# A change to a kernel

A Trainium2 kernel in raw Bass for eight cores. Each change is traced through the code before it is run; then its result is given, and at the end why.

## The inputs

From the reference program:

~~~python
kernel_name = 'mk_seq_preln_d1_jaxref_2048_64ff3f'
~~~

The reference program's inputs, by name, type and shape, before any split over the cores:

~~~text
L0_attn_x: float32 [2, 4096, 2048]
L0_attn_Wqkv: float32 [2048, 6144]
L0_attn_bqkv: float32 [6144]
L0_attn_Wout: float32 [2048, 2048]
L0_attn_bout: float32 [2048]
L0_attn_slopes: float32 [16]
L0_ffn_w_gate: float32 [2048, 8]
L0_ffn_wi_0: float32 [8, 2048, 1024]
L0_ffn_wi_1: float32 [8, 2048, 1024]
L0_ffn_wo: float32 [8, 1024, 2048]
~~~

## The kernel

This version passes the check below. Parts that the changes do not touch are left out, as marked.

~~~python
import contextlib
import numpy as np
import ml_dtypes
import concourse.bass as bass
import concourse.mybir as mybir
from concourse.bass_utils import run_bass_kernel_spmd
F32 = mybir.dt.float32
BF16 = mybir.dt.bfloat16
U32 = mybir.dt.uint32
AF = mybir.ActivationFunctionType
ALU = mybir.AluOpType
P = 128
NT = 8
NPT = 24
NTT = NPT + NT
H = 16
NPAIR = 8
C = 2048
NCH = 16
NE = 8
M = 1024
NHC = 8
KB = 1024
KiB = 1024
NB = 23
NW = 10
NW2 = 4
NCONV = (NE - 1) * NW
BIG = 20000
NCR = 8 + 8 + 64 + 64 + NB + NB + 1 + 1 + 1 + NW
def build_program():
    nc = bass.Bass("TRN2", target_bir_lowering=False)
    stack = contextlib.ExitStack()
    def dram(name, shape, dtype, kind):
        return nc.dram_tensor(name, shape, dtype, kind=kind).ap()
    d_x = dram("xs", [KB, C], F32, "ExternalInput")
    d_xp = dram("xp", [NPT * P, C], F32, "ExternalInput")
    d_wkv = dram("wkv_im", [NPAIR, P, NCH * 512], F32, "ExternalInput")
    d_wq = dram("wq_im", [NPAIR, P, NCH * 256], F32, "ExternalInput")
    d_bkv = dram("bkv_im", [NPAIR, 512], F32, "ExternalInput")
    d_bq = dram("bq_im", [P, H], F32, "ExternalInput")
    d_wout = dram("wout", [C, C], F32, "ExternalInput")
    d_bout = dram("bout", [1, C], F32, "ExternalInput")
    d_slopes = dram("slopes", [1, H], F32, "ExternalInput")
    d_wg = dram("wg_im", [P, NCH * NE], F32, "ExternalInput")
    d_wffn = dram("wffn_im", [NE * NW * P, 2 * C], F32, "ExternalInput")
    d_sq = dram("c_sq", [P, 4 * P], BF16, "ExternalInput")
    d_pts = dram("c_pts", [P, 2 * (NPT + 1)], F32, "ExternalInput")
    d_wo32 = dram("wo32_im", [NE * NW2 * P, C], F32, "ExternalInput")
    d_tri = dram("c_tri2", [P, 2 * P], BF16, "ExternalInput")
    d_rt = dram("c_rt", [P, NCR], F32, "ExternalInput")
    d_zero = dram("c_zero", [P, C], F32, "ExternalInput")
    d_minit = dram("c_minit", [NE * KB + NB * P, 2], F32, "ExternalInput")
    d_y = dram("y", [KB + P, C], F32, "ExternalOutput")
    d_xn = dram("xnd", [KB + P, C], BF16, "Internal")
    d_meta = dram("metad", [NE * KB + NB * P, 2], F32, "Internal")
    d_wb = dram("wbd", [NCONV * P, 2 * C], BF16, "Internal")
    d_aT = dram("aTd", [NPAIR, P, 2 * KB], BF16, "Internal")
    B = 18 * KiB
    def at(name, shape, dtype, off):
        return nc.alloc_sbuf_tensor_at(name, shape, dtype, offset=B + off)
    s_xT = at("s_xT", [P, NTT * C], BF16, 0)
    s_wkv = at("s_wkv", [P, 2 * NCH * 512], BF16, 128 * KiB)
    s_wq = at("s_wq", [P, NCH * 256], BF16, 160 * KiB)
    s_aT = at("s_aT", [P, 2 * KB], BF16, 168 * KiB)
    s_xh0 = at("s_xh0", [P, C], BF16, 172 * KiB)
    s_xh1 = at("s_xh1", [P, C], BF16, 168 * KiB)
    s_xi01 = at("s_xi01", [P, 2 * C], F32, 144 * KiB)
    s_xi2 = at("s_xi2", [P, C], F32, 120 * KiB)
    s_wgf = at("s_wgf", [P, NCH * NE], F32, 160 * KiB)
    o = 176 * KiB
    def nxt(name, shape, dtype):
        nonlocal o
        h = at(name, shape, dtype, o)
        o += (int(np.prod(shape[1:])) * (2 if dtype == BF16 else 4) + 31) // 32 * 32
        return h
    s_qT = nxt("s_qT", [P, 2 * KB], BF16)
# ... lines 78 to 90 left out
    NKV = 6
    o_kv = o
    s_kv = nxt("s_kv", [P, NKV * 512], BF16)
    NKP = 4
# ... lines 95 to 108 left out
    s_xr0 = at("s_xr0", [P, C], F32, 152 * KiB)
    s_xr1 = at("s_xr1", [P, C], F32, 176 * KiB)
    s_xr2 = at("s_xr2", [P, C], F32, 144 * KiB)
    s_bout = at("s_bout", [P, C], F32, 160 * KiB)
    s_xn0 = at("s_xn0", [P, C], BF16, 172 * KiB)
    s_xn1 = at("s_xn1", [P, C], BF16, 92 * KiB)
    s_x2T = at("s_x2T", [P, 2 * C], BF16, o_kv)
    s_tri2 = at("s_tri2", [P, 2 * P], BF16, o_dec)
    s_rt = at("s_rt", [P, NCR], F32, o_bkv)
    r = o_bkv + KiB
    def nxr(name, shape, dtype):
        nonlocal r
        h = at(name, shape, dtype, r)
        r += (int(np.prod(shape[1:])) * (2 if dtype == BF16 else 4) + 31) // 32 * 32
        return h
    s_lgt = nxr("s_lgt", [P, NE], F32)
    s_max8 = nxr("s_max8", [P, NE], F32)
    s_idx8 = nxr("s_idx8", [P, NE], U32)
    s_idxf = nxr("s_idxf", [P, 2], F32)
    s_dx = nxr("s_dx", [P, 1], F32)
    s_den = nxr("s_den", [P, 1], F32)
    s_oh = nxr("s_oh", [P, 2 * NE], F32)
    s_ohs = nxr("s_ohs", [P, NE], BF16)
    s_rk = nxr("s_rk", [P, NE], F32)
    s_ohr = nxr("s_ohr", [P, 2 * NE], F32)
    s_pos = nxr("s_pos", [P, 2 * 2], U32)
    s_posf = nxr("s_posf", [P, 2], F32)
    s_meta = nxr("s_meta", [P, 2 * 4], F32)
    s_carry = nxr("s_carry", [P, NE], F32)
    s_cnt = nxr("s_cnt", [P, NE], F32)
    assert r <= o_bkv + 2 * KiB, r - o_bkv
    s_wo = at("s_wo", [P, 4 * 2 * C], BF16, 0)
    s_xg = at("s_xg", [P, 3 * C], BF16, 32 * KiB)
    s_xgT = at("s_xgT", [P, 2 * C], BF16, 44 * KiB)
    s_silu = at("s_silu", [P, 2 * KB], BF16, 52 * KiB)
    s_inter = at("s_inter", [P, 2 * KB], BF16, 56 * KiB)
    s_inT = at("s_inT", [P, 2 * KB], BF16, 60 * KiB)
    s_yb = at("s_yb", [P, 2 * C], F32, 64 * KiB)
    s_wi = at("s_wi", [P, 8 * 2 * C], BF16, 96 * KiB)
    r = 80 * KiB
    s_t64 = nxr("s_t64", [P, 64], F32)
    s_u64 = nxr("s_u64", [P, 64], F32)
    s_nb = nxr("s_nb", [P, NE], F32)
    s_end = nxr("s_end", [P, NE], F32)
    s_ge = nxr("s_ge", [P, NB * NE], F32)
    s_gn = nxr("s_gn", [P, NB * NE], F32)
    s_eb = nxr("s_eb", [P, NB + 1], F32)
    s_off = nxr("s_off", [P, NB], F32)
    s_row = nxr("s_row", [P, NB], F32)
    s_midx = nxr("s_midx", [P, NB], U32)
    s_chg = nxr("s_chg", [P, NB], F32)
    s_wr = nxr("s_wr", [P, NB], F32)
    s_widx = nxr("s_widx", [P, NB * NW], U32)
    s_wr2 = nxr("s_wr2", [P, NB], F32)
    s_widx2 = nxr("s_widx2", [P, NB * NW2], U32)
    s_mt = nxr("s_mt", [P, NB * 2], F32)
    assert r <= 92 * KiB, r
    q = 0
    def rtcols(n):
        nonlocal q
        q += n
        return s_rt[:, q - n:q]
    c_iota8, c_e1024, c_thr, c_pre = rtcols(8), rtcols(8), rtcols(64), rtcols(64)
    c_b, c_bp, c_p, c_pw, c_pw2, c_w128 = rtcols(NB), rtcols(NB), rtcols(1), rtcols(1), rtcols(1), rtcols(NW)
    def xr(tt):
        return (s_xr0, s_xr1, s_xr2)[tt % 3]
    def xn(tt):
        return s_xn1 if tt % 2 else s_xn0
    def piece(c):
        if c < 8:
            return s_wi[:, c * 2 * C:(c + 1) * 2 * C]
        if c < NW:
            return s_wo[:, (c - 8) * 2 * C:(c - 7) * 2 * C]
        return s_wo[:, (c - 6) * C:(c - 5) * C]
# ... lines 183 to 186 left out
    pbs = [stack.enter_context(nc.psum_tensor(f"pb{i}", [P, 512], F32)) for i in range(8)]
    def pbank(i, n=512):
        return pbs[i].ap()[:, 0:n]
    def pbankb(i, n):
        return pbs[i].ap().bitcast(BF16)[:, 0:n]
    def sem(name):
        return stack.enter_context(nc.semaphore(name))
    def semn(name, n=2):
        return [sem(name + str(i)) for i in range(n)]
    d_const, d_wkvl, d_wql, d_bkvl = sem("d_const"), semn("d_wkvl"), sem("d_wql"), sem("d_bkvl")
    d_xl, d_aTo, d_aTl, d_wo2l = semn("d_xl", 3), sem("d_aTo"), sem("d_aTl"), semn("d_wo2l", 16)
    d_boutl, d_xrl, d_x1o, d_xno = sem("d_boutl"), semn("d_xrl", 3), semn("d_x1o", 3), semn("d_xno")
    d_init, d_initp, d_rtl, d_cv, d_ms = sem("d_init"), sem("d_initp"), sem("d_rtl"), semn("d_cv"), semn("d_ms")
    d_mt, d_xg, d_w, d_sc = semn("d_mt", 4), semn("d_xg", 3), semn("d_w", NW + NW2), sem("d_sc")
    a_neg, a_con, a_dec, a_qrow, a_std, a_ln, a_te = (sem(n) for n in ("a_neg", "a_con", "a_dec", "a_qrow", "a_std", "a_ln", "a_te"))
    a_kp, a_kt, a_o, a_q = sem("a_kp"), sem("a_kt"), sem("a_o"), sem("a_q")
    a_dx, a_xt, a_sl, a_y = sem("a_dx"), sem("a_xt"), sem("a_sl"), sem("a_y")
    v_own, v_set, v_rs, v_dec = sem("v_own"), sem("v_set"), sem("v_rs"), sem("v_dec")
    v_agg, v_nmr, v_te, v_kv, v_s, v_sbf = (sem(n) for n in ("v_agg", "v_nmr", "v_te", "v_kv", "v_s", "v_sbf"))
    v_scm, v_qd, v_res, v_mx, v_oh, v_pos = (sem(n) for n in ("v_scm", "v_qd", "v_res", "v_mx", "v_oh", "v_pos"))
    v_midx, v_widx, v_xt, v_in, v_it, v_y = (sem(n) for n in ("v_midx", "v_widx", "v_xt", "v_in", "v_it", "v_y"))
    p_tp, p_kv, p_su, p_q, p_kt, p_sc, p_o = (sem(n) for n in ("p_tp", "p_kv", "p_su", "p_q", "p_kt", "p_sc", "p_o"))
    p_op, p_g, p_rk = sem("p_op"), sem("p_g"), sem("p_rk")
    p_xt, p_f1, p_it, p_f2 = sem("p_xt"), sem("p_f1"), sem("p_it"), sem("p_f2")
    g_xb = sem("g_xb")
    def xbuf(n):
        return n % 3 if n <= 26 else (n - 27) % 2
    def xprev(n):
        before = [m for m in range(n) if xbuf(m) == xbuf(n)]
        return before[-1] if before else None
    def xuse(n):
        return len([m for m in range(n + 1) if xbuf(m) == xbuf(n)])
    def xtile(n):
        b = xbuf(n)
        return s_xi2[:, :] if b == 2 else s_xi01[:, b * C:(b + 1) * C]
    def xhat(n):
        return s_xh1 if n % 2 else s_xh0
    def tbank(n):
        if n >= 28:
            return 7, 2
        return (4, 5) if n % 2 else (6, 7)
    def units(p):
        if p == 0:
            seq = []
            for t in range(NTT):
                seq.append(("kv", t))
                if t == 25:
                    seq += [("q", 0), ("q", 1)]
                if t == 29:
                    seq += [("q", 2), ("q", 3)]
            return seq
        return [("q", g) for g in range(4)] + [("kv", t) for t in range(NTT)]
    def slots_after(p, unit):
        kind, i = unit
        if kind == "kv":
            return [(p, i - NPT)] if i >= NPT else []
        return [(p - 1, 8 + i)] if p >= 1 else []
    QBANK = (7, 2, 7, 2)
    def kvstep(p, t):
        return NTT * p + t
    def su(p, t):
        return 31 * p + t
    def kvsl(s, a, b):
        base = (s % NKV) * 512
        return s_kv[:, base + a:base + b]
    def kpsl(m, hh):
        base = (m % NKP) * 256 + hh * P
        return s_kp[:, base:base + P]
    def in_slot(j, lag):
        c = j - lag
        return c if 0 <= c < NT else None
    OPBANK = ((0, 1), (3, 7))
    def sync_program(sp):
        def load_x(n):
            if xprev(n) is not None:
                sp.wait_ge(a_ln, xprev(n) + 1)
            src = d_xp[n * P:(n + 1) * P, :] if n < NPT else d_x[(n - NPT) * P:(n - NPT + 1) * P, :]
            sp.dma_start(out=xtile(n), in_=src).then_inc(d_xl[xbuf(n)], 16)
# ... lines 265 to 269 left out
        for n in range(1, NTT):
            load_x(n)
        sp.dma_start(out=d_y[KB:KB + P, :], in_=d_zero).then_inc(d_init, 16)
        sp.dma_start(out=d_meta, in_=d_minit).then_inc(d_init, 16)
        for p in range(1, NPAIR):
            sp.wait_ge(v_kv, NTT * p)
# ... lines 276 to 284 left out
        def load_xr(tt):
            sp.dma_start(out=xr(tt)[:, :], in_=d_x[tt * P:(tt + 1) * P, :]).then_inc(d_xrl[tt % 3], 16)
# ... lines 287 to 295 left out
        for tt in range(NT):
# ... lines 297 to 300 left out
            sp.wait_ge(v_res, 2 * (tt + 1))
            sp.dma_start(out=d_y[rows, :], in_=xr(tt)[:, :]).then_inc(d_x1o[tt % 3], 16)
            sp.wait_ge(a_ln, NTT + tt + 1)
            sp.dma_start(out=d_xn[rows, :], in_=xn(tt)[:, :]).then_inc(d_xno[tt % 2], 16)
    def pool_program(po):
        def load_wkv(p):
            if p == 1:
                po.wait_ge(a_ln, NTT)
            elif p >= 2:
                po.wait_ge(p_kv, NTT * (p - 1))
            for hf in range(2):
                dst = s_wkv[:, (p % 2) * 8192 + hf * 4096:(p % 2) * 8192 + (hf + 1) * 4096]
                po.dma_start(out=dst, in_=d_wkv[p, :, hf * 4096:(hf + 1) * 4096]).then_inc(d_wkvl[hf], 16)
        def load_wq(p):
            if p == 0:
                po.wait_ge(v_set, 2)
            else:
                po.wait_ge(p_q, 4 * p)
            po.dma_start(out=s_wq[:], in_=d_wq[p]).then_inc(d_wql, 16)
        def convert(i):
            if i >= 2:
                po.wait_ge(d_cv[i % 2], 16 * (i // 2))
            po.dma_start(out=d_wb[i * P:(i + 1) * P, :], in_=d_wffn[(NW + i) * P:(NW + i + 1) * P, :]).then_inc(d_cv[i % 2], 16)
        load_wkv(0)
        load_wq(0)
        po.dma_start(out=d_xn[KB:KB + P, :], in_=d_zero).then_inc(d_initp, 16)
        for i in range(6):
            po.wait_ge(a_ln, 8 + 4 * i)
# ... lines 329 to 338 left out
            po.wait_ge(p_kv, kvstep(NPAIR - 1, h) + 1)
            po.dma_start(out=s_wo2[:, h * C:(h + 1) * C], in_=d_wout[h * P:(h + 1) * P, :]).then_inc(d_wo2l[h], 16)
        po.wait_ge(p_kv, NTT * NPAIR)
        def load_first(c):
            src = d_wffn[c * P:(c + 1) * P, :] if c < NW else d_wo32[(c - NW) * P:(c - NW + 1) * P, :]
            po.dma_start(out=piece(c), in_=src).then_inc(d_w[c], 16)
        def scatter_meta(tt):
            par = tt % 2
            po.wait_ge(v_pos, tt + 1)
            for k in range(2):
                po.indirect_dma_start(
                    d_meta, bass.IndirectOffsetOnAxis(ap=s_pos[:, 2 * par + k:2 * par + k + 1], axis=0),
                    s_meta[:, 4 * par + 2 * k:4 * par + 2 * k + 2], None).then_inc(d_ms[par], 16)
        def add_bout(tt):
            po.wait_ge(d_xrl[tt % 3], 16 * (tt // 3 + 1))
            po.tensor_tensor(xr(tt)[:, :], xr(tt)[:, :], s_bout[:], ALU.add).then_inc(g_xb, 1)
        for c in range(6):
            load_first(c)
        po.wait_ge(d_boutl, 16)
        po.wait_ge(d_init, 32)
        po.wait_ge(d_initp, 16)
        for tt in range(NT):
            add_bout(tt)
            if tt >= 3:
                scatter_meta(tt - 3)
        po.wait_ge(d_x1o[2], 32)
        po.wait_ge(a_ln, NTT + 6)
        load_first(6)
        scatter_meta(NT - 3)
        po.wait_ge(d_x1o[0], 48)
        po.wait_ge(a_ln, NTT + 7)
        load_first(7)
        scatter_meta(NT - 2)
        scatter_meta(NT - 1)
        def gather_meta(b):
            po.indirect_dma_start(s_mt[:, 2 * b:2 * b + 2], None, d_meta,
                                  bass.IndirectOffsetOnAxis(ap=s_midx[:, b:b + 1], axis=0)).then_inc(d_mt[b % 4], 16)
        def tokens(b):
            return bass.IndirectOffsetOnAxis(ap=s_mt[:].bitcast(U32)[:, 2 * b:2 * b + 1], axis=0)
        def gather_x(b):
            po.wait_ge(d_mt[b % 4], 16 * (b // 4 + 1))
            if b >= 3:
                po.wait_ge(p_xt, 2 * (b - 2))
            po.indirect_dma_start(s_xg[:, (b % 3) * C:(b % 3 + 1) * C], None, d_xn, tokens(b)).then_inc(d_xg[b % 3], 16)
        def gather_w2(b, i):
            po.indirect_dma_start(piece(NW + i), None, d_wo32,
                                  bass.IndirectOffsetOnAxis(ap=s_widx2[:, b * NW2 + i:b * NW2 + i + 1], axis=0),
                                  bounds_check=last_row2, oob_is_err=False).then_inc(d_w[NW + i], 16)
        def gather_w(b, c):
            po.indirect_dma_start(piece(c), None, d_wb,
                                  bass.IndirectOffsetOnAxis(ap=s_widx[:, b * NW + c:b * NW + c + 1], axis=0),
                                  bounds_check=last_row, oob_is_err=False).then_inc(d_w[c], 16)
        def scatter_y(b):
            po.wait_ge(a_y, 2 * (b + 1))
            po.wait_ge(v_y, 2 * (b + 1))
            if b >= 1:
                po.wait_ge(d_sc, 16 * b)
            po.indirect_dma_start(d_y, tokens(b), s_yb[:, (b % 2) * C:(b % 2 + 1) * C], None,
                                  compute_op=ALU.add).then_inc(d_sc, 16)
        po.wait_ge(v_midx, 1)
        po.wait_ge(d_ms[0], 16 * NT)
        po.wait_ge(d_ms[1], 16 * NT)
        for b in range(4):
            gather_meta(b)
        po.wait_ge(d_xno[0], 64)
        po.wait_ge(d_xno[1], 64)
        gather_x(0)
        gather_x(1)
        po.wait_ge(p_op, 2 * NT)
        for c in range(8, NW + NW2):
            load_first(c)
        last_row = po.to_reg(NCONV * P - 1)
        last_row2 = po.to_reg(NE * NW2 * P - 1)
        po.wait_ge(v_widx, 2)
        for par in range(2):
# ... lines 414 to 417 left out
        for b in range(NB):
# ... lines 419 to 421 left out
                gather_meta(b + 4)
            if b + 1 < NB:
                for c in range(8):
                    po.wait_ge(p_f1, 8 * b + c + 1)
                    gather_w(b + 1, c)
            if b >= 1:
                for c in range(8, NW):
                    po.wait_ge(p_f2, 8 * (b - 1) + 2 * (c - 7))
                    gather_w(b, c)
                for i in range(NW2):
                    po.wait_ge(p_f2, 8 * (b - 1) + 5 + i)
                    gather_w2(b, i)
                scatter_y(b - 1)
        scatter_y(NB - 1)
        po.wait_ge(d_sc, 16 * NB)
    def scalar_program(act):
        act.wait_ge(v_set, 3)
        for t in range(NPT + 1):
            act.activation(s_rs[:, t * H:(t + 1) * H], s_negs[:], AF.Exp, scale=s_pts[:, t:t + 1]).then_inc(a_con, 1)
        act.activation(s_dcoef[:], s_negs[:], AF.Exp, scale=float(P)).then_inc(a_con, 1)
        def exp_qrow(p):
            for hh in range(2):
                act.activation(s_qrow[:, hh * P:(hh + 1) * P], c_iota, AF.Exp,
                               scale=s_negs[:, 2 * p + hh:2 * p + hh + 1]).then_inc(a_qrow, 1)
        def exp_decay(p):
            if p >= 1:
                act.wait_ge(v_scm, NT * p)
            for hh in range(2):
                act.activation(s_dec[:, hh * P:(hh + 1) * P], c_diff, AF.Exp,
                               scale=s_negs[:, 2 * p + hh:2 * p + hh + 1]).then_inc(a_dec, 1)
        exp_qrow(0)
        exp_decay(0)
        def std(n, par):
            act.wait_ge(v_agg, n + 1)
            act.activation(s_rstd[:, par:par + 1], s_aggr[:, 2 * par + 1:2 * par + 2], AF.Sqrt, bias=s_eps[:]).then_inc(a_std, 1)
        def apply(n, src, dst, par):
            act.wait_ge(v_nmr, n + 1)
            if n >= 2:
                act.wait_ge(p_tp, 2 * (n - 1))
            act.activation(dst, src, AF.Identity, bias=s_nmr[:, par:par + 1], scale=s_rstd[:, par:par + 1]).then_inc(a_ln, 1)
        def evict_t(n):
            act.wait_ge(p_tp, 2 * n + 1)
            act.copy(s_xT[:, n * C:n * C + KB], pbankb(tbank(n)[0], KB)).then_inc(a_te, 1)
        def first_norm(n):
            apply(n, xtile(n), xhat(n)[:, :], n % 2)
        def kprime(p, t):
            s, m = kvstep(p, t), su(p, t)
            act.wait_ge(v_kv, s + 1)
            if p == 0 and t == 0:
                act.wait_ge(v_rs, 1)
            if m >= NKP:
                act.wait_ge(p_su, m - NKP + 1)
            col = min(t, NPT) * H + 2 * p
            act.activation(kpsl(m, 0), kvsl(s, 0, P), AF.Identity, scale=s_rs[:, col:col + 1])
            act.activation(kpsl(m, 1), kvsl(s, P, 2 * P), AF.Identity, scale=s_rs[:, col + 1:col + 2]).then_inc(a_kp, 1)
        def slot(p, j):
            c = in_slot(j, 2)
# ... lines 479 to 485 left out
            if c is not None:
# ... lines 487 to 492 left out
                dst = s_aT[:].rearrange("p (h t) -> p h t", h=2)[:, :, c * P:(c + 1) * P]
                act.copy(dst, pbank(6, 256).rearrange("p (h t) -> p h t", h=2)).then_inc(a_o, 1)
        def evict_q(p, g):
            q = 4 * p + g
            half, hh = g // 2, g % 2
            act.wait_ge(p_q, q + 1)
            if p >= 1:
                act.wait_ge(p_sc, NT * (p - 1) + 4 * (half + 1))
            dst = s_qT[:, hh * KB + half * 512:hh * KB + (half + 1) * 512]
            act.activation(dst, pbank(QBANK[g]), AF.Identity, bias=s_bq[:, 2 * p + hh:2 * p + hh + 1]).then_inc(a_q, 1)
        std(0, 0)
        first_norm(0)
# ... lines 505 to 537 left out
        def evict_t2(tt):
            n = NTT + tt
            act.wait_ge(p_tp, 2 * n + 1)
            act.copy(s_x2T[:, (tt % 2) * C:(tt % 2) * C + KB], pbankb(4, KB)).then_inc(a_te, 1)
        def gate_exp(tt):
            act.wait_ge(v_mx, tt + 1)
            act.activation(s_dx[:], s_max8[:, 0:1], AF.Exp, bias=s_max8[:, 1:2], scale=-1.0).then_inc(a_dx, 1)
        for tt in range(NT):
            n, par = NTT + tt, tt % 2
# ... lines 547 to 555 left out
        gate_exp(NT - 1)
        def evict_x(b):
            act.wait_ge(p_xt, 2 * b + 1)
            act.copy(s_xgT[:, (b % 2) * C:(b % 2) * C + KB], pbankb(6, KB)).then_inc(a_xt, 1)
        def silu(b):
            par = b % 2
            act.wait_ge(p_f1, 8 * (b + 1))
            if b >= 2:
                act.wait_ge(v_in, 2 * (b - 1))
            for i in range(2):
                act.activation(s_silu[:, par * KB + i * 512:par * KB + (i + 1) * 512], pbank(i), AF.Silu).then_inc(a_sl, 1)
        def evict_y(b, half):
            par = b % 2
            act.wait_ge(p_f2, 8 * b + 4 * half + 4)
            if half == 0 and b >= 2:
                act.wait_ge(d_sc, 16 * (b - 1))
            y0 = par * C + half * KB
            act.activation(s_yb[:, y0:y0 + 512], pbank(4), AF.Copy, scale=s_mt[:, 2 * b + 1:2 * b + 2]).then_inc(a_y, 1)
        evict_x(0)
        for b in range(NB):
            silu(b)
            if b >= 1:
                evict_y(b - 1, 0)
            if b + 1 < NB:
                evict_x(b + 1)
            if b >= 1:
                evict_y(b - 1, 1)
        evict_y(NB - 1, 0)
        evict_y(NB - 1, 1)
    def vector_program(ve):
        own = 0
        def then_own(inst):
            nonlocal own
            own += 1
            inst.then_inc(v_own, 1)
        ve.memset(s_eps[:], 1e-5).then_inc(v_set, 1)
        ve.wait_ge(d_const, 5 * 16)
        ve.tensor_copy(s_wg[:], s_wgf[:]).then_inc(v_set, 1)
        ve.tensor_scalar(s_negs[:], s_slo[:], -1.0, None, ALU.mult).then_inc(v_set, 1)
        def stats(n, xsl, par):
            stt = s_stat[:, par * 24:par * 24 + 24]
            for q in range(4):
                then_own(ve.bn_stats(stt[:, 6 * q:6 * q + 6], xsl[:, 512 * q:512 * (q + 1)]))
            ve.wait_ge(v_own, own)
            if n >= 2:
                ve.wait_ge(a_ln, n - 1)
            ve.bn_aggr(s_aggr[:, par * 2:par * 2 + 2], stt).then_inc(v_agg, 1)
        def scales(n, par):
            rst = s_rstd[:, par:par + 1]
            ve.wait_ge(a_std, n + 1)
            then_own(ve.reciprocal(rst, rst))
            ve.wait_ge(v_own, own)
            ve.tensor_scalar(s_nmr[:, par:par + 1], s_aggr[:, 2 * par:2 * par + 1], rst, -1.0, ALU.mult, ALU.mult).then_inc(v_nmr, 1)
        def first_stats(n):
            ve.wait_ge(d_xl[xbuf(n)], 16 * xuse(n))
            stats(n, xtile(n), n % 2)
        def evict_t(n):
            ve.wait_ge(p_tp, 2 * n + 2)
            ve.tensor_copy(s_xT[:, n * C + KB:(n + 1) * C], pbankb(tbank(n)[1], KB)).then_inc(v_te, 1)
        def evict_kv(p, t):
# ... lines 616 to 620 left out
            if u >= 0:
# ... lines 622 to 624 left out
                else:
                    ve.wait_ge(p_o, NT * up + ut - NPT + 1)
            ve.tensor_tensor(kvsl(s, 0, 512), pbank(s % 2), s_bkv[:], ALU.add).then_inc(v_kv, 1)
        def mask_decay(p):
            ve.wait_ge(a_dec, 2 * (p + 1))
            ve.tensor_tensor(s_dec[:].rearrange("p (h t) -> p h t", h=2), s_dec[:].rearrange("p (h t) -> p h t", h=2),
                             c_tri.unsqueeze(1).broadcast_to([P, 2, P]), ALU.mult).then_inc(v_dec, 1)
        def first_state(p):
            k = NT * p
            ve.wait_ge(p_su, su(p, NPT))
            if p >= 1:
                ve.wait_ge(v_sbf, k)
                ve.wait_ge(p_o, k - 3)
            ve.tensor_copy(s_S[:], pbank(2, 256)).then_inc(v_s, 1)
            ve.tensor_copy(s_Sbf[:, (k % 4) * 256:(k % 4 + 1) * 256], pbank(2, 256)).then_inc(v_sbf, 1)
        def slot(p, j):
            c = in_slot(j, 2)
# ... lines 642 to 657 left out
            if c is not None:
# ... lines 659 to 662 left out
                if k >= 2:
                    ve.wait_ge(p_o, k - 1)
                ve.tensor_tensor(s_scm[:, (k % 2) * 256:(k % 2 + 1) * 256], pbank(5, 256), s_dec[:], ALU.mult).then_inc(v_scm, 1)
        def evict_q(p, g):
            q = 4 * p + g
            half, hh = g // 2, g % 2
            ve.wait_ge(a_q, q + 1)
            if g == 0:
                ve.wait_ge(a_qrow, 2 * (p + 1))
            if p >= 1:
                ve.wait_ge(p_o, NT * (p - 1) + 4 * (half + 1))
            dst = s_qdT[:, hh * KB + half * 512:hh * KB + (half + 1) * 512]
            row = s_qrow[:, hh * P:(hh + 1) * P].unsqueeze(1).broadcast_to([P, 4, P])
            ve.scalar_tensor_tensor(dst.rearrange("p (c t) -> p c t", c=4), pbank(QBANK[g]).rearrange("p (c t) -> p c t", c=4),
                                    s_bq[:, 2 * p + hh:2 * p + hh + 1], row, ALU.add, ALU.mult).then_inc(v_qd, 1)
        first_stats(0)
        scales(0, 0)
# ... lines 680 to 689 left out
        mask = s_pts[:, NPT + 1:].unsqueeze(2).broadcast_to([P, NPT + 1, H])
        ve.tensor_tensor(rs3, rs3, mask, ALU.mult).then_inc(v_rs, 1)
        mask_decay(0)
        for p in range(NPAIR):
# ... lines 694 to 719 left out
        def residual(tt, half):
            ve.wait_ge(p_op, 2 * tt + half + 1)
            if half == 0:
                ve.wait_ge(g_xb, tt + 1)
            for b in range(2):
                cs = slice(half * KB + b * 512, half * KB + (b + 1) * 512)
                res = ve.tensor_tensor(xr(tt)[:, cs], pbank(OPBANK[half][b]), xr(tt)[:, cs], ALU.add)
            res.then_inc(v_res, 1)
        def evict_t2(tt):
            n = NTT + tt
            ve.wait_ge(p_tp, 2 * n + 2)
            ve.tensor_copy(s_x2T[:, (tt % 2) * C + KB:(tt % 2 + 1) * C], pbankb(5, KB)).then_inc(v_te, 1)
        def chain(inst):
            then_own(inst)
            ve.wait_ge(v_own, own)
        oh3 = s_oh[:].rearrange("p (k e) -> p k e", k=2)
        ohr3 = s_ohr[:].rearrange("p (k e) -> p k e", k=2)
        def top2(tt):
            par = tt % 2
            ve.wait_ge(p_g, tt + 1)
            chain(ve.tensor_copy(s_lgt[:], pbank(6, NE)))
            if tt >= 1:
                ve.wait_ge(a_dx, tt)
            ve.max(s_max8[:], s_lgt[:]).then_inc(v_mx, 1)
            ve.wait_ge(v_mx, tt + 1)
            chain(ve.max_index(s_idx8[:], s_max8[:], s_lgt[:]))
            chain(ve.tensor_copy(s_idxf[:], s_idx8[:, 0:2]))
            if tt == 0:
                ve.wait_ge(d_rtl, 32)
                then_own(ve.tensor_copy(s_carry[:], c_e1024))
            for k in range(2):
                then_own(ve.tensor_scalar(oh3[:, k, :], c_iota8, s_idxf[:, k:k + 1], None, ALU.is_equal))
            ve.wait_ge(v_own, own)
            ve.tensor_tensor(s_ohs[:], oh3[:, 0, :], oh3[:, 1, :], ALU.add).then_inc(v_oh, 1)
            ve.wait_ge(a_dx, tt + 1)
            chain(ve.tensor_scalar(s_den[:], s_dx[:], 1.0, None, ALU.add))
            if tt >= 2:
                ve.wait_ge(d_ms[par], 32 * (tt // 2))
            w1, w2 = s_meta[:, 4 * par + 1:4 * par + 2], s_meta[:, 4 * par + 3:4 * par + 4]
            chain(ve.reciprocal(w1, s_den[:]))
            then_own(ve.tensor_mul(w2, s_dx[:], w1))
            for k in range(2):
                tok = s_meta[:].bitcast(U32)[:, 4 * par + 2 * k:4 * par + 2 * k + 1]
                then_own(ve.tensor_scalar(tok, c_p, float(tt * P), None, ALU.add))
            ve.wait_ge(p_rk, tt + 1)
            chain(ve.tensor_tensor(s_rk[:], pbank(2)[:, 0:NE], s_carry[:], ALU.add))
            then_own(ve.tensor_tensor(s_carry[:], pbank(2)[:, NE:2 * NE], s_carry[:], ALU.add))
            chain(ve.tensor_tensor(ohr3, oh3, s_rk[:].unsqueeze(1).broadcast_to([P, 2, NE]), ALU.mult))
            chain(ve.tensor_reduce(s_posf[:], ohr3, mybir.AxisListType.X, ALU.add))
            ve.tensor_copy(s_pos[:, 2 * par:2 * par + 2], s_posf[:]).then_inc(v_pos, 1)
        for tt in range(NT):
            n, par = NTT + tt, tt % 2
            residual(tt, 0)
            if tt >= 2:
                top2(tt - 2)
            residual(tt, 1)
# ... lines 776 to 787 left out
        AX = mybir.AxisListType.X
# ... lines 789 to 799 left out
        chain(ve.tensor_tensor(gn3, ge3, s_nb[:].unsqueeze(1).broadcast_to([P, NB, NE]), ALU.mult))
        chain(ve.tensor_reduce(s_off[:], gn3, AX, ALU.add))
        chain(ve.scalar_tensor_tensor(s_row[:], s_eb[:, 1:NB + 1], float(KB), c_bp, ALU.mult, ALU.add))
        ve.scalar_tensor_tensor(s_midx[:], s_off[:], -float(P), s_row[:], ALU.mult, ALU.add).then_inc(v_midx, 1)
        then_own(ve.tensor_tensor(s_chg[:], s_eb[:, 1:NB + 1], s_eb[:, 0:NB], ALU.is_gt))
        chain(ve.tensor_scalar(s_wr[:], s_eb[:, 1:NB + 1], float(NW * P), c_pw, ALU.mult, ALU.add))
        chain(ve.scalar_tensor_tensor(s_wr[:], s_chg[:], -float(BIG), s_wr[:], ALU.mult, ALU.add))
        ve.tensor_tensor(s_widx[:].rearrange("p (b c) -> p b c", c=NW), s_wr[:].unsqueeze(2).broadcast_to([P, NB, NW]),
                         c_w128.unsqueeze(1).broadcast_to([P, NB, NW]), ALU.add).then_inc(v_widx, 1)
        chain(ve.tensor_scalar(s_wr2[:], s_eb[:, 1:NB + 1], float(NW2 * P), c_pw2, ALU.mult, ALU.add))
        chain(ve.scalar_tensor_tensor(s_wr2[:], s_chg[:], -float(BIG), s_wr2[:], ALU.mult, ALU.add))
        ve.tensor_tensor(s_widx2[:].rearrange("p (b c) -> p b c", c=NW2), s_wr2[:].unsqueeze(2).broadcast_to([P, NB, NW2]),
                         c_w128[:, 0:NW2].unsqueeze(1).broadcast_to([P, NB, NW2]), ALU.add).then_inc(v_widx, 1)
        def evict_x(b):
            ve.wait_ge(p_xt, 2 * b + 2)
            ve.tensor_copy(s_xgT[:, (b % 2) * C + KB:(b % 2 + 1) * C], pbankb(7, KB)).then_inc(v_xt, 1)
        def product(b):
            par = b % 2
            for i in range(2):
                sl = slice(par * KB + i * 512, par * KB + (i + 1) * 512)
                ve.wait_ge(a_sl, 2 * b + i + 1)
                ve.tensor_tensor(s_inter[:, sl], s_silu[:, sl], pbank(2 + i), ALU.mult).then_inc(v_in, 1)
        def evict_i(b):
            ve.wait_ge(p_it, b + 1)
            ve.tensor_copy(s_inT[:, (b % 2) * KB:(b % 2 + 1) * KB], pbankb(0, KB)).then_inc(v_it, 1)
        def evict_y(b, half):
            par = b % 2
            ve.wait_ge(p_f2, 8 * b + 4 * half + 4)
            if half == 0:
                ve.wait_ge(d_mt[b % 4], 16 * (b // 4 + 1))
                if b >= 2:
                    ve.wait_ge(d_sc, 16 * (b - 1))
            y0 = par * C + half * KB + 512
            ve.tensor_scalar(s_yb[:, y0:y0 + 512], pbank(5), s_mt[:, 2 * b + 1:2 * b + 2], None, ALU.mult).then_inc(v_y, 1)
        evict_x(0)
        for b in range(NB):
            product(b)
            if b >= 1:
                evict_y(b - 1, 0)
            if b + 1 < NB:
                evict_x(b + 1)
            evict_i(b)
            if b >= 1:
                evict_y(b - 1, 1)
        evict_y(NB - 1, 0)
        evict_y(NB - 1, 1)
    def tensor_program(te):
        te.wait_ge(d_const, 5 * 16)
        def transposes(n, banks, src):
            te.wait_ge(a_ln, n + 1)
            for i in range(2):
                for q in range(8):
                    ch = 8 * i + q
                    tp = te.transpose(pbankb(banks[i], KB)[:, q * P:(q + 1) * P], src[:, ch * P:(ch + 1) * P], c_ident)
                tp.then_inc(p_tp, 1)
        def first_transposes(n):
            if n >= 28:
                te.wait_ge(v_qd, 2)
            prev = n - 1 if n >= 29 else n - 2
            if prev >= 0:
                te.wait_ge(a_te, prev + 1)
                te.wait_ge(v_te, prev + 1)
            transposes(n, tbank(n), xhat(n))
# ... lines 863 to 876 left out
        def state(p, t):
            s, m = kvstep(p, t), su(p, t)
            te.wait_ge(a_kp, m + 1)
            if t == 0 and p >= 1:
                te.wait_ge(v_sbf, NT * (p - 1) + 1)
                te.wait_ge(v_qd, 4 * p + 4)
            for hh in range(2):
                mm = te.matmul(pbank(2)[:, hh * P:(hh + 1) * P], kpsl(m, hh), kvsl(s, 256 + hh * P, 256 + (hh + 1) * P),
                               start=(t == 0 and hh == 0), stop=(t == NPT - 1), skip_group_check=True)
            mm.then_inc(p_su, 1)
        def slot(p, j):
            c = in_slot(j, 2)
            if c is not None:
# ... lines 890 to 899 left out
                if c < NT - 1:
                    m = su(p, NPT + c)
                    te.wait_ge(a_kp, m + 1)
                    te.wait_ge(v_s, k + 1 if c else k)
                    for hh in range(2):
                        mm = te.matmul(pbank(3)[:, hh * P:(hh + 1) * P], kpsl(m, hh), kvsl(s, 256 + hh * P, 256 + (hh + 1) * P),
# ... lines 906 to 974 left out
        def transposes2(tt):
            n = NTT + tt
            te.wait_ge(a_te, n)
            te.wait_ge(v_te, n)
            transposes(n, (4, 5), xn(tt))
        def gate(tt):
            n = NTT + tt
            te.wait_ge(a_te, n + 1)
            te.wait_ge(v_te, n + 1)
            if tt >= 1:
                te.wait_ge(v_oh, tt)
            for ch in range(NCH):
                mm = te.matmul(pbank(6, NE), s_x2T[:, (tt % 2) * C + ch * P:(tt % 2) * C + (ch + 1) * P],
                               s_wg[:, ch * NE:(ch + 1) * NE], start=(ch == 0), stop=(ch == NCH - 1))
            mm.then_inc(p_g, 1)
        def rank(tt):
            if tt == 0:
                te.wait_ge(d_rtl, 32)
            te.wait_ge(v_oh, tt + 1)
            if tt >= 1:
                te.wait_ge(v_pos, tt)
            te.matmul(pbank(2)[:, 0:NE], s_tri2[:, 0:P], s_ohs[:], start=True, stop=True, skip_group_check=True)
            te.matmul(pbank(2)[:, NE:2 * NE], s_tri2[:, P:2 * P], s_ohs[:], start=False, stop=True,
                      skip_group_check=True).then_inc(p_rk, 1)
# ... lines 999 to 1023 left out
        for tt in range(NT):
# ... lines 1025 to 1041 left out
        def transposes_x(b):
            te.wait_ge(d_xg[b % 3], 16 * (b // 3 + 1))
            if b >= 1:
                te.wait_ge(a_xt, b)
                te.wait_ge(v_xt, b)
            for i in range(2):
                for q in range(8):
                    ch = 8 * i + q
                    tp = te.transpose(pbankb(6 + i, KB)[:, q * P:(q + 1) * P],
                                      s_xg[:, (b % 3) * C + ch * P:(b % 3) * C + (ch + 1) * P], c_ident)
                tp.then_inc(p_xt, 1)
        def transposes_i(b):
            te.wait_ge(v_in, 2 * (b + 1))
            for hc in range(NHC):
                tp = te.transpose(pbankb(0, KB)[:, hc * P:(hc + 1) * P],
                                  s_inter[:, (b % 2) * KB + hc * P:(b % 2) * KB + (hc + 1) * P], c_ident)
            tp.then_inc(p_it, 1)
        def ffn1(b):
# ... lines 1060 to 1064 left out
            for ch in range(NCH):
                c = ch // 2
                if ch % 2 == 0:
                    te.wait_ge(d_w[c], 16 * (b + 1))
                lhs = s_xgT[:, (b % 2) * C + ch * P:(b % 2) * C + (ch + 1) * P]
                for i in range(4):
# ... lines 1071 to 1074 left out
        def ffn2(b, half):
            te.wait_ge(v_it, b + 1)
            if 2 * b + half >= 1:
                te.wait_ge(a_y, 2 * b + half)
                te.wait_ge(v_y, 2 * b + half)
            for hc in range(NHC):
                c = 8 + hc // 4 if half == 0 else NW + hc // 2
                if hc % (2 if half else 4) == 0:
                    te.wait_ge(d_w[c], 16 * (b + 1))
                lhs = s_inT[:, (b % 2) * KB + hc * P:(b % 2) * KB + (hc + 1) * P]
                for i in range(2):
# ... lines 1086 to 1108 left out
_PROG_CACHE = {}
def _get_program():
    if "prog" not in _PROG_CACHE:
        _PROG_CACHE["prog"] = build_program()
    return _PROG_CACHE["prog"]
def make_in_maps(L0_attn_x, L0_attn_Wqkv, L0_attn_bqkv, L0_attn_Wout, L0_attn_bout,
# ... lines 1115 to 1135 left out
    diff = (jj[None, :] - jj[:, None]) * tri
    sq = np.concatenate([np.eye(P, dtype=f32), diff, tri, np.broadcast_to(jj[None, :], (P, P))], axis=1)
    sq = np.ascontiguousarray(sq.astype(ml_dtypes.bfloat16))
    tri2 = np.concatenate([(jj[:, None] < jj[None, :]).astype(f32), np.ones((P, P), f32)], axis=1)
    tri2 = np.ascontiguousarray(tri2.astype(ml_dtypes.bfloat16))
    w1 = np.concatenate([wi0, wi1], axis=2).reshape(NE, 8, 2, P, C).transpose(0, 1, 3, 2, 4).reshape(NE, 8, P, 2 * C)
    w2 = wo[:, :, 0:KB].reshape(NE, 2, 4, P, KB).transpose(0, 1, 3, 2, 4).reshape(NE, 2, P, 2 * C)
    wo32_im = np.ascontiguousarray(wo[:, :, KB:].reshape(NE, 4, 2, P, KB).transpose(0, 1, 3, 2, 4).reshape(NE * NW2 * P, C))
    wffn_im = np.ascontiguousarray(np.concatenate([w1, w2], axis=1).reshape(NE * NW * P, 2 * C))
    e8 = np.arange(NE, dtype=f32)
    thr = np.broadcast_to(P * e8[None, :], (NE, NE)).copy()
    thr[0, 0] = -1.0
    pre = (e8[None, :] <= e8[:, None]).astype(f32)
    row = np.concatenate([e8, KB * e8, thr.reshape(-1), pre.reshape(-1), np.arange(NB, dtype=f32)])
    rt = np.concatenate([np.broadcast_to(row[None, :], (P, row.size)),
                         P * np.arange(NB, dtype=f32)[None, :] + jj[:, None],
                         jj[:, None], jj[:, None] - NW * P + BIG, jj[:, None] + BIG,
                         np.broadcast_to(P * np.arange(NW, dtype=f32)[None, :], (P, NW))], axis=1)
    rt = np.ascontiguousarray(rt.astype(f32))
    zero = np.zeros((P, C), f32)
    minit = np.zeros((NE * KB + NB * P, 2), f32)
    minit[:, 0] = (KB + np.arange(NE * KB + NB * P) % P).astype(np.uint32).view(f32)
    in_maps = []
    for r in range(8):
        b, s = r // 4, r % 4
        xp = np.zeros((NPT * P, C), f32)
        if s > 0:
            xp[NPT * P - s * KB:] = x[b, 0:s].reshape(s * KB, C)
        pts = np.zeros((P, 2 * (NPT + 1)), f32)
        for pt in range(NPT - s * 8, NPT):
            pts[:, pt] = (P - jj) + P * (NPT - 1 - pt)
            pts[:, NPT + 1 + pt] = 1.0
        pts[:, NPT] = P - jj
        pts[:, 2 * NPT + 1] = 1.0
        in_maps.append({
# ... lines 1171 to 1174 left out
            "slopes": slopes, "wg_im": wg_im, "wffn_im": wffn_im,
            "c_sq": sq, "c_pts": pts, "wo32_im": wo32_im, "c_tri2": tri2, "c_rt": rt, "c_zero": zero, "c_minit": minit,
        })
    return in_maps
def kernel(L0_attn_x, L0_attn_Wqkv, L0_attn_bqkv, L0_attn_Wout, L0_attn_bout,
           L0_attn_slopes, L0_ffn_w_gate, L0_ffn_wi_0, L0_ffn_wi_1, L0_ffn_wo):
    nc = _get_program()
    in_maps = make_in_maps(L0_attn_x, L0_attn_Wqkv, L0_attn_bqkv, L0_attn_Wout, L0_attn_bout,
                           L0_attn_slopes, L0_ffn_w_gate, L0_ffn_wi_0, L0_ffn_wi_1, L0_ffn_wo)
    res = run_bass_kernel_spmd(nc, in_maps, core_ids=list(range(8)))
    shards = [res.results[r]["y"][:KB] for r in range(8)]
    out = np.stack(shards, axis=0).reshape(2, 4 * KB, C).astype(np.float32)
    return out
~~~

## The check

Each version is built for the chip and then run in the instruction-level simulator with its race detector on. The run must end, and the outputs must be finite and agree with the reference within bounds. A version can fail by a data race, a semaphore race, a deadlock, NaN or inf, wrong values, a read of memory that it has not written, or a refusal by the build. The simulator fills memory that was never written with NaN and refuses most reads of bytes that still belong to an earlier tile.

## Change 1, to the kernel above

~~~diff
--- before.py
+++ after.py
@@ -27,6 +27,8 @@
 NW2 = 4
 NCONV = (NE - 1) * NW
 BIG = 20000
+NMT = 4
+NYB = 3
 NCR = 8 + 8 + 64 + 64 + NB + NB + 1 + 1 + 1 + NW
 def build_program():
     nc = bass.Bass("TRN2", target_bir_lowering=False)
@@ -50,10 +52,10 @@
     d_tri = dram("c_tri2", [P, 2 * P], BF16, "ExternalInput")
     d_rt = dram("c_rt", [P, NCR], F32, "ExternalInput")
     d_zero = dram("c_zero", [P, C], F32, "ExternalInput")
-    d_minit = dram("c_minit", [NE * KB + NB * P, 2], F32, "ExternalInput")
+    d_minit = dram("c_minit", [NE * KB + NB * P, NMT], F32, "ExternalInput")
     d_y = dram("y", [KB + P, C], F32, "ExternalOutput")
     d_xn = dram("xnd", [KB + P, C], BF16, "Internal")
-    d_meta = dram("metad", [NE * KB + NB * P, 2], F32, "Internal")
+    d_meta = dram("metad", [NE * KB + NB * P, NMT], F32, "Internal")
     d_wb = dram("wbd", [NCONV * P, 2 * C], BF16, "Internal")
     d_aT = dram("aTd", [NPAIR, P, 2 * KB], BF16, "Internal")
     B = 18 * KiB
@@ -133,7 +135,9 @@
     s_ohr = nxr("s_ohr", [P, 2 * NE], F32)
     s_pos = nxr("s_pos", [P, 2 * 2], U32)
     s_posf = nxr("s_posf", [P, 2], F32)
-    s_meta = nxr("s_meta", [P, 2 * 4], F32)
+    s_meta = nxr("s_meta", [P, 2 * 2 * NMT], F32)
+    s_sec = nxr("s_sec", [P, 1], F32)
+    s_tok = nxr("s_tok", [P, 2], F32)
     s_carry = nxr("s_carry", [P, NE], F32)
     s_cnt = nxr("s_cnt", [P, NE], F32)
     assert r <= o_bkv + 2 * KiB, r - o_bkv
@@ -143,7 +147,7 @@
     s_silu = at("s_silu", [P, 2 * KB], BF16, 52 * KiB)
     s_inter = at("s_inter", [P, 2 * KB], BF16, 56 * KiB)
     s_inT = at("s_inT", [P, 2 * KB], BF16, 60 * KiB)
-    s_yb = at("s_yb", [P, 2 * C], F32, 64 * KiB)
+    s_yb = at("s_yb", [P, NYB * C], F32, 160 * KiB)
     s_wi = at("s_wi", [P, 8 * 2 * C], BF16, 96 * KiB)
     r = 80 * KiB
     s_t64 = nxr("s_t64", [P, 64], F32)
@@ -161,7 +165,7 @@
     s_widx = nxr("s_widx", [P, NB * NW], U32)
     s_wr2 = nxr("s_wr2", [P, NB], F32)
     s_widx2 = nxr("s_widx2", [P, NB * NW2], U32)
-    s_mt = nxr("s_mt", [P, NB * 2], F32)
+    s_mt = nxr("s_mt", [P, NB * NMT], F32)
     assert r <= 92 * KiB, r
     q = 0
     def rtcols(n):
@@ -197,7 +201,7 @@
     d_xl, d_aTo, d_aTl, d_wo2l = semn("d_xl", 3), sem("d_aTo"), sem("d_aTl"), semn("d_wo2l", 16)
     d_boutl, d_xrl, d_x1o, d_xno = sem("d_boutl"), semn("d_xrl", 3), semn("d_x1o", 3), semn("d_xno")
     d_init, d_initp, d_rtl, d_cv, d_ms = sem("d_init"), sem("d_initp"), sem("d_rtl"), semn("d_cv"), semn("d_ms")
-    d_mt, d_xg, d_w, d_sc = semn("d_mt", 4), semn("d_xg", 3), semn("d_w", NW + NW2), sem("d_sc")
+    d_mt, d_xg, d_w, d_sc = semn("d_mt", 4), semn("d_xg", 3), semn("d_w", NW + NW2), semn("d_sc")
     a_neg, a_con, a_dec, a_qrow, a_std, a_ln, a_te = (sem(n) for n in ("a_neg", "a_con", "a_dec", "a_qrow", "a_std", "a_ln", "a_te"))
     a_kp, a_kt, a_o, a_q = sem("a_kp"), sem("a_kt"), sem("a_o"), sem("a_q")
     a_dx, a_xt, a_sl, a_y = sem("a_dx"), sem("a_xt"), sem("a_sl"), sem("a_y")
@@ -348,7 +352,7 @@
             for k in range(2):
                 po.indirect_dma_start(
                     d_meta, bass.IndirectOffsetOnAxis(ap=s_pos[:, 2 * par + k:2 * par + k + 1], axis=0),
-                    s_meta[:, 4 * par + 2 * k:4 * par + 2 * k + 2], None).then_inc(d_ms[par], 16)
+                    s_meta[:, NMT * (2 * par + k):NMT * (2 * par + k + 1)], None).then_inc(d_ms[par], 16)
         def add_bout(tt):
             po.wait_ge(d_xrl[tt % 3], 16 * (tt // 3 + 1))
             po.tensor_tensor(xr(tt)[:, :], xr(tt)[:, :], s_bout[:], ALU.add).then_inc(g_xb, 1)
@@ -371,15 +375,16 @@
         scatter_meta(NT - 2)
         scatter_meta(NT - 1)
         def gather_meta(b):
-            po.indirect_dma_start(s_mt[:, 2 * b:2 * b + 2], None, d_meta,
+            po.indirect_dma_start(s_mt[:, NMT * b:NMT * (b + 1)], None, d_meta,
                                   bass.IndirectOffsetOnAxis(ap=s_midx[:, b:b + 1], axis=0)).then_inc(d_mt[b % 4], 16)
-        def tokens(b):
-            return bass.IndirectOffsetOnAxis(ap=s_mt[:].bitcast(U32)[:, 2 * b:2 * b + 1], axis=0)
+        def tokens(b, col=0):
+            return bass.IndirectOffsetOnAxis(ap=s_mt[:].bitcast(U32)[:, NMT * b + col:NMT * b + col + 1], axis=0)
         def gather_x(b):
             po.wait_ge(d_mt[b % 4], 16 * (b // 4 + 1))
             if b >= 3:
                 po.wait_ge(p_xt, 2 * (b - 2))
-            po.indirect_dma_start(s_xg[:, (b % 3) * C:(b % 3 + 1) * C], None, d_xn, tokens(b)).then_inc(d_xg[b % 3], 16)
+            po.indirect_dma_start(s_xg[:, (b % 3) * C:(b % 3 + 1) * C], None, d_xn, tokens(b),
+                                  bounds_check=last_tok if b >= 3 else last_x, oob_is_err=False).then_inc(d_xg[b % 3], 16)
         def gather_w2(b, i):
             po.indirect_dma_start(piece(NW + i), None, d_wo32,
                                   bass.IndirectOffsetOnAxis(ap=s_widx2[:, b * NW2 + i:b * NW2 + i + 1], axis=0),
@@ -388,13 +393,16 @@
             po.indirect_dma_start(piece(c), None, d_wb,
                                   bass.IndirectOffsetOnAxis(ap=s_widx[:, b * NW + c:b * NW + c + 1], axis=0),
                                   bounds_check=last_row, oob_is_err=False).then_inc(d_w[c], 16)
-        def scatter_y(b):
-            po.wait_ge(a_y, 2 * (b + 1))
-            po.wait_ge(v_y, 2 * (b + 1))
-            if b >= 1:
-                po.wait_ge(d_sc, 16 * b)
-            po.indirect_dma_start(d_y, tokens(b), s_yb[:, (b % 2) * C:(b % 2 + 1) * C], None,
-                                  compute_op=ALU.add).then_inc(d_sc, 16)
+        def scatter_y(b, second):
+            if second:
+                if b >= 1:
+                    po.wait_ge(d_sc[0], 16 * b)
+            else:
+                po.wait_ge(a_y, 2 * (b + 1))
+                po.wait_ge(v_y, 2 * (b + 1))
+            po.indirect_dma_start(d_y, tokens(b, 2 + second), s_yb[:, (b % NYB) * C:(b % NYB + 1) * C], None,
+                                  compute_op=ALU.add, bounds_check=last_tok, oob_is_err=False).then_inc(d_sc[second], 16)
+        last_tok, last_x = po.to_reg(KB - 1), po.to_reg(KB + P - 1)
         po.wait_ge(v_midx, 1)
         po.wait_ge(d_ms[0], 16 * NT)
         po.wait_ge(d_ms[1], 16 * NT)
@@ -431,9 +439,12 @@
                 for i in range(NW2):
                     po.wait_ge(p_f2, 8 * (b - 1) + 5 + i)
                     gather_w2(b, i)
-                scatter_y(b - 1)
-        scatter_y(NB - 1)
-        po.wait_ge(d_sc, 16 * NB)
+                scatter_y(b - 1, 0)
+                scatter_y(b - 1, 1)
+        scatter_y(NB - 1, 0)
+        scatter_y(NB - 1, 1)
+        po.wait_ge(d_sc[0], 16 * NB)
+        po.wait_ge(d_sc[1], 16 * NB)
     def scalar_program(act):
         act.wait_ge(v_set, 3)
         for t in range(NPT + 1):
@@ -565,12 +576,12 @@
             for i in range(2):
                 act.activation(s_silu[:, par * KB + i * 512:par * KB + (i + 1) * 512], pbank(i), AF.Silu).then_inc(a_sl, 1)
         def evict_y(b, half):
-            par = b % 2
             act.wait_ge(p_f2, 8 * b + 4 * half + 4)
-            if half == 0 and b >= 2:
-                act.wait_ge(d_sc, 16 * (b - 1))
-            y0 = par * C + half * KB
-            act.activation(s_yb[:, y0:y0 + 512], pbank(4), AF.Copy, scale=s_mt[:, 2 * b + 1:2 * b + 2]).then_inc(a_y, 1)
+            if half == 0 and b >= NYB:
+                act.wait_ge(d_sc[0], 16 * (b - NYB + 1))
+                act.wait_ge(d_sc[1], 16 * (b - NYB + 1))
+            y0 = (b % NYB) * C + half * KB
+            act.activation(s_yb[:, y0:y0 + 512], pbank(4), AF.Copy, scale=s_mt[:, NMT * b + 1:NMT * b + 2]).then_inc(a_y, 1)
         evict_x(0)
         for b in range(NB):
             silu(b)
@@ -747,6 +758,7 @@
             if tt == 0:
                 ve.wait_ge(d_rtl, 32)
                 then_own(ve.tensor_copy(s_carry[:], c_e1024))
+            then_own(ve.tensor_scalar(s_sec[:], s_idxf[:, 0:1], s_idxf[:, 1:2], float(BIG), ALU.is_gt, ALU.mult))
             for k in range(2):
                 then_own(ve.tensor_scalar(oh3[:, k, :], c_iota8, s_idxf[:, k:k + 1], None, ALU.is_equal))
             ve.wait_ge(v_own, own)
@@ -755,12 +767,19 @@
             chain(ve.tensor_scalar(s_den[:], s_dx[:], 1.0, None, ALU.add))
             if tt >= 2:
                 ve.wait_ge(d_ms[par], 32 * (tt // 2))
-            w1, w2 = s_meta[:, 4 * par + 1:4 * par + 2], s_meta[:, 4 * par + 3:4 * par + 4]
+            m0 = 2 * NMT * par
+            w1, w2 = s_meta[:, m0 + 1:m0 + 2], s_meta[:, m0 + NMT + 1:m0 + NMT + 2]
             chain(ve.reciprocal(w1, s_den[:]))
             then_own(ve.tensor_mul(w2, s_dx[:], w1))
+            mu = s_meta[:].bitcast(U32)
+            chain(ve.tensor_scalar(s_tok[:, 0:1], c_p, s_sec[:], float(tt * P), ALU.add, ALU.add))
+            then_own(ve.tensor_scalar(s_tok[:, 1:2], c_p, s_sec[:], float(BIG + tt * P), ALU.subtract, ALU.add))
             for k in range(2):
-                tok = s_meta[:].bitcast(U32)[:, 4 * par + 2 * k:4 * par + 2 * k + 1]
-                then_own(ve.tensor_scalar(tok, c_p, float(tt * P), None, ALU.add))
+                then_own(ve.tensor_scalar(mu[:, m0 + NMT * k:m0 + NMT * k + 1], c_p, float(tt * P), None, ALU.add))
+            ve.wait_ge(v_own, own)
+            then_own(ve.tensor_copy(mu[:, m0 + 2:m0 + 4], s_tok[:]))
+            for k in range(2):
+                then_own(ve.tensor_copy(mu[:, m0 + NMT + 2 + k:m0 + NMT + 3 + k], s_tok[:, 1 - k:2 - k]))
             ve.wait_ge(p_rk, tt + 1)
             chain(ve.tensor_tensor(s_rk[:], pbank(2)[:, 0:NE], s_carry[:], ALU.add))
             then_own(ve.tensor_tensor(s_carry[:], pbank(2)[:, NE:2 * NE], s_carry[:], ALU.add))
@@ -823,14 +842,14 @@
             ve.wait_ge(p_it, b + 1)
             ve.tensor_copy(s_inT[:, (b % 2) * KB:(b % 2 + 1) * KB], pbankb(0, KB)).then_inc(v_it, 1)
         def evict_y(b, half):
-            par = b % 2
             ve.wait_ge(p_f2, 8 * b + 4 * half + 4)
             if half == 0:
                 ve.wait_ge(d_mt[b % 4], 16 * (b // 4 + 1))
-                if b >= 2:
-                    ve.wait_ge(d_sc, 16 * (b - 1))
-            y0 = par * C + half * KB + 512
-            ve.tensor_scalar(s_yb[:, y0:y0 + 512], pbank(5), s_mt[:, 2 * b + 1:2 * b + 2], None, ALU.mult).then_inc(v_y, 1)
+                if b >= NYB:
+                    ve.wait_ge(d_sc[0], 16 * (b - NYB + 1))
+                    ve.wait_ge(d_sc[1], 16 * (b - NYB + 1))
+            y0 = (b % NYB) * C + half * KB + 512
+            ve.tensor_scalar(s_yb[:, y0:y0 + 512], pbank(5), s_mt[:, NMT * b + 1:NMT * b + 2], None, ALU.mult).then_inc(v_y, 1)
         evict_x(0)
         for b in range(NB):
             product(b)
@@ -1153,7 +1172,8 @@
                          np.broadcast_to(P * np.arange(NW, dtype=f32)[None, :], (P, NW))], axis=1)
     rt = np.ascontiguousarray(rt.astype(f32))
     zero = np.zeros((P, C), f32)
-    minit = np.zeros((NE * KB + NB * P, 2), f32)
+    minit = np.zeros((NE * KB + NB * P, NMT), f32)
+    minit[:, 2:] = np.array([BIG], np.uint32).view(f32)
     minit[:, 0] = (KB + np.arange(NE * KB + NB * P) % P).astype(np.uint32).view(f32)
     in_maps = []
     for r in range(8):
~~~

### Trace

1. The hunks in order.
 - `NMT = 4`, `NYB = 3`: new constants.
 - `c_minit`, `metad`: rows grow from 2 to 4 words.
 - `s_meta` grows to 16 words; `s_sec` and `s_tok` are new.
 - `s_yb`: three slots of 8 KiB, moved from 64 KiB to 160 KiB.
 - `s_mt`: 4 words a block.
 - `d_sc`: becomes two semaphores.
 - Pool: strides of `scatter_meta`, `gather_meta`, `tokens`; a bounds check on `gather_x`; `scatter_y` split into a first and a second accumulate; registers `last_tok`, `last_x`; two closing waits.
 - Scalar and Vector `evict_y`: slot `b % NYB`, waits on both `d_sc`.
 - Vector `top2`: computes `s_sec`, `s_tok` and four more meta columns.
 - Host: `minit` columns 2 and 3 hold the bits of 20000.

2. Space. In the region from `o_bkv + KiB`, with 32-byte rounding, the first six tiles take 192, `s_oh` 64, `s_ohs` 32, `s_rk` 32, `s_ohr` 64, `s_pos` 32, `s_posf` 32, `s_meta` 64, and `s_sec`, `s_tok`, `s_carry`, `s_cnt` 128. The total is 640 bytes under a limit of 1024. `s_mt` is 23*16 = 368 bytes, rounded to 384, in a 12 KiB region that holds about 4.4 KiB.

3. `s_yb` now covers 160 to 184 KiB. `s_wi` ends at 96 + 64 = 160, so they touch without overlap. Old tenants include `s_bout` (160-168), `s_aT`/`s_xh1` (168-172), `s_xn0` (172-176) and `s_xr1` (176-184). Could a late reader still hold slot 0 or 1? Pool reads `s_bout` in `add_bout`, and `residual` waits `g_xb`; pool also waits `d_xno[0]` at 64 before `gather_x(0)`. `evict_y(0)` follows `p_f2`, downstream of that gather and of `p_op`, so both are clear.

4. Slot 2 lies on `s_xr1`, whose last store (tt = 7) brings `d_x1o[1]` to 48. The printed pool lines wait only on `d_x1o[2]` and `d_x1o[0]`. Lines 414 to 417 and 419 to 421 are left out, and so is any wait on `d_x1o[1]` there. `d_y` rows of tt = 7 needed that store finished before the accumulates of the earlier version too. No fault can be rested on the unseen lines.

5. `top2`. `s_sec` = (idx0 > idx1) * 20000. It is tracked by `then_own`, and `ve.wait_ge(v_own, own)` after the one-hot loop precedes its readers. With sec = 0, `s_tok` = (token, 20000 + token); with sec = 20000, it is (20000 + token, token). Row k = 0 receives (tok0, tok1). Row k = 1 receives tok1 in column 2 (k = 0) and tok0 in column 3 (k = 1). The lower expert therefore gets the valid token in the "first" column and the higher expert in the "second". The values are exact below 2^24. The new `v_own` wait orders `s_tok` before its copies, and the chained `s_rk` wait covers the copies before `v_pos`. The wait on `d_ms[par]` still precedes the overwrites. Operands are legal: `[P, 1]` fp32 scalars and a casting copy.

6. Padding rows. Does a skipped gather leave NaN in `s_xg`? Blocks 0, 1, 2 use `last_x` = 1151, and padding tokens run 1024 to 1151, so all three slots fill completely. From block 3 a padding row keeps old finite data; its weight is 0 and its scatter columns hold 20000 > 1023. Nothing unwritten is read.

7. Are the first accumulates of different blocks in conflict, now that no wait separates them? Each token is first in exactly one row of metadata, so their `d_y` rows are disjoint. The actual rows do not collide.

8. A second accumulate must follow the first of the same token, which lies in an earlier block. The line is `po.wait_ge(d_sc[0], 16 * b)`. The calls are issued as `scatter_y(b - 1, 0)` then `scatter_y(b - 1, 1)`. By hand:
 - b = 0: first(0) issued; second(0) waits on nothing and is issued.
 - b = 1: first(1) is issued after `a_y` and `v_y` reach 4, with no `d_sc` wait; then second(1) waits `d_sc[0]` >= 16. Two DMAs that add 16 each have been issued, so up to 32 may arrive.

 Must the 16 come from first(0)? The removed code waited `d_sc` at 16 * b before issuing block b, so only one increment was ever outstanding. That wait no longer stands before the first accumulate.

9. Could another wait settle first(0) before first(1) is issued? `evict_y(1)` has `b >= NYB` false, so it waits on no `d_sc`. Gathers in between wait on `p_f1`, `p_f2`, `d_mt`, `p_xt`, none of which follows from first(0) landing. First(0) and first(1) can both be in flight. The Trainium skill's DMA page states that two DMAs on one queue are not ordered in completion, that a software-generated DMA posts +1 from each of 16 engines, and that two in flight on one semaphore can pass a wait early. So 16 may be 8 from each, or all from first(1).

10. A middle trip, b = 10: second(9) has ensured at most `d_sc[0]` >= 144; first(10) is already issued when second(10) waits 160, while up to 176 may arrive. `evict_y(10)` asks for 16*8 = 128, which covers only firsts 0 to 7 even on a strict reading, so firsts 9 and 10 are not separated by it. The same pattern holds up to b = 22, where the wait is 352 with 368 issued.

11. Do the buffer waits carry the same ambiguity? `evict_y(3, 0)` waits both `d_sc` at 16, while pool may already have issued accumulates of blocks 1 and 2. `d_sc[1]` has no wait between successive second accumulates either. The other printed DMA waits here stay clear of this: `d_mt` has four semaphores, `d_xg` three, `d_ms` is awaited at the total issued.

12. Deadlock: `evict_y(b)` needs the accumulates of b - 3, issued in pool trip b - 2, whose waits reach `p_f2`, `a_y` and `v_y` of b - 3 and `p_f1` of b - 2. No cycle is seen. The closing waits ask for exactly 16 * 23 on each semaphore.

13. Weighing. Arithmetic, space and padding hold. The clear fault is that second(1) waits for 16 on `d_sc[0]` while two unordered increments of 16 are outstanding. It arises on the code's structure rather than on particular data. Its consequence, an accumulate losing a sum, is a race that follows from this wait. The forecast is a semaphore race on `d_sc`; the remaining doubt is whether the detector treats completions of one pool queue as ordered.

Verdict before the run: it fails with a semaphore race (chance of passing: 20 in 100).

### Result

The version failed with a semaphore race.

~~~text
SemaphoreRace: Pool (I-718) waits for semaphore $163 d_sc0 >= 16, which can be met by Pool (I-680) (incremented it to 16) and also by Pool (I-717) (incremented it to 32): on hardware the wait may pass after either.
~~~

## Trying a fix

Step 8 found this fault: I-718 is the wait of `scatter_y(1, 1)` for first(0), while I-680 and I-717 are first(0) and first(1), both adding to `d_sc0`. The repair here separates in-flight DMAs by slot; `d_sc[1]` and the `evict_y` waits of step 11 follow it.

~~~diff
--- before.py
+++ after.py
@@ -202,5 +202,6 @@
     d_boutl, d_xrl, d_x1o, d_xno = sem("d_boutl"), semn("d_xrl", 3), semn("d_x1o", 3), semn("d_xno")
     d_init, d_initp, d_rtl, d_cv, d_ms = sem("d_init"), sem("d_initp"), sem("d_rtl"), semn("d_cv"), semn("d_ms")
-    d_mt, d_xg, d_w, d_sc = semn("d_mt", 4), semn("d_xg", 3), semn("d_w", NW + NW2), semn("d_sc")
+    d_mt, d_xg, d_w = semn("d_mt", 4), semn("d_xg", 3), semn("d_w", NW + NW2)
+    d_sc = [semn("d_sc_a", NYB), semn("d_sc_b", NYB)]
     a_neg, a_con, a_dec, a_qrow, a_std, a_ln, a_te = (sem(n) for n in ("a_neg", "a_con", "a_dec", "a_qrow", "a_std", "a_ln", "a_te"))
     a_kp, a_kt, a_o, a_q = sem("a_kp"), sem("a_kt"), sem("a_o"), sem("a_q")
@@ -397,10 +398,10 @@
             if second:
                 if b >= 1:
-                    po.wait_ge(d_sc[0], 16 * b)
+                    po.wait_ge(d_sc[0][(b - 1) % NYB], 16 * ((b - 1) // NYB + 1))
             else:
                 po.wait_ge(a_y, 2 * (b + 1))
                 po.wait_ge(v_y, 2 * (b + 1))
             po.indirect_dma_start(d_y, tokens(b, 2 + second), s_yb[:, (b % NYB) * C:(b % NYB + 1) * C], None,
-                                  compute_op=ALU.add, bounds_check=last_tok, oob_is_err=False).then_inc(d_sc[second], 16)
+                                  compute_op=ALU.add, bounds_check=last_tok, oob_is_err=False).then_inc(d_sc[second][b % NYB], 16)
         last_tok, last_x = po.to_reg(KB - 1), po.to_reg(KB + P - 1)
         po.wait_ge(v_midx, 1)
@@ -444,6 +445,7 @@
         scatter_y(NB - 1, 0)
         scatter_y(NB - 1, 1)
-        po.wait_ge(d_sc[0], 16 * NB)
-        po.wait_ge(d_sc[1], 16 * NB)
+        for k in range(NYB):
+            po.wait_ge(d_sc[0][k], 16 * len(range(k, NB, NYB)))
+            po.wait_ge(d_sc[1][k], 16 * len(range(k, NB, NYB)))
     def scalar_program(act):
         act.wait_ge(v_set, 3)
@@ -579,6 +581,6 @@
             act.wait_ge(p_f2, 8 * b + 4 * half + 4)
             if half == 0 and b >= NYB:
-                act.wait_ge(d_sc[0], 16 * (b - NYB + 1))
-                act.wait_ge(d_sc[1], 16 * (b - NYB + 1))
+                act.wait_ge(d_sc[0][b % NYB], 16 * (b // NYB))
+                act.wait_ge(d_sc[1][b % NYB], 16 * (b // NYB))
             y0 = (b % NYB) * C + half * KB
             act.activation(s_yb[:, y0:y0 + 512], pbank(4), AF.Copy, scale=s_mt[:, NMT * b + 1:NMT * b + 2]).then_inc(a_y, 1)
@@ -847,6 +849,6 @@
                 ve.wait_ge(d_mt[b % 4], 16 * (b // 4 + 1))
                 if b >= NYB:
-                    ve.wait_ge(d_sc[0], 16 * (b - NYB + 1))
-                    ve.wait_ge(d_sc[1], 16 * (b - NYB + 1))
+                    ve.wait_ge(d_sc[0][b % NYB], 16 * (b // NYB))
+                    ve.wait_ge(d_sc[1][b % NYB], 16 * (b // NYB))
             y0 = (b % NYB) * C + half * KB + 512
             ve.tensor_scalar(s_yb[:, y0:y0 + 512], pbank(5), s_mt[:, NMT * b + 1:NMT * b + 2], None, ALU.mult).then_inc(v_y, 1)
~~~

Block b reuses its semaphores only after both `evict_y(b, 0)` calls have awaited block b - 3, so each holds one DMA in flight. `scatter_y(b, 1)` awaits first(b - 1), and earlier firsts follow through Pool's previous waits. The closing counts are 8, 8 and 7 blocks. Four more semaphores are needed. A hidden risk is the detector's view of unordered accumulates into disjoint rows of `d_y`, besides the unseen wait for `s_xr1`; both look smaller than the gain. Chance of passing: 80 in 100.

The patched version passed the check.

The run bears out the cause and the count of one DMA in flight per semaphore; the patched version was not run on a chip. The patch cures the fault. Every part of the change stays, both accumulate series and three slots, and the price is four more semaphores. No run tested the `evict_y` hunks or the split of `d_sc[1]` alone, so their need is not shown. The forecast's two hidden risks did not show.

## Why change 1 failed

The rule is in the message and on the Trainium skill's DMA page: two DMAs in flight on one semaphore can meet a wait before the first has landed. The earlier kernel ran `po.wait_ge(d_sc, 16 * b)` before every accumulate after the first, so one increment was outstanding. A chip is exposed too: the second accumulate could read a `d_y` row before the first writes it and lose a sum (not run).

The trace in hindsight. The forecast was right. Steps 8 and 9 decided it.

One part of step 9 is false: the 16 cannot be "all from first(1)". By the Trainium skill's DMA page, an engine's increment lands only after every earlier write of that engine, so first(1)'s increment from an engine follows first(0)'s from the same engine. The 16 can still be a mix, such as two from each of eight engines, while the other eight have not landed first(0), so the race stands. Step 2's "about 4.4 KiB" is slightly off: the tiles listed there take 4416 bytes, about 4.3 KiB, which changes nothing.

Step 11's buffer waits are no further ambiguity of the same kind: `evict_y(b)` first waits `p_f2`, which follows the full count of a `gather_w` that pool issued after the accumulates of block b - 3, and each engine's increment lands only after its earlier writes. The result settles step 13's doubt for this wait: the detector does not treat the increments of first(0) and first(1) on `d_sc0` as ordered. Step 4 rested on left-out lines and stays open from print; the patched version keeps that buffer placement and passed.

To carry over. When a change drops the wait that kept one DMA outstanding on a semaphore, count the increments that can be issued before every remaining wait on it; a wait for less than that total identifies no particular DMA, unless the waiter already knows that the increments it counts have landed, or the increments it does not count are ordered after those it counts, as when an earlier wait, on this engine or another, has held them back.
